# A change to a kernel

A Trainium2 kernel in raw Bass. Each change is traced through the code before it is run; then its result is given, and at the end why.

## The inputs

From the reference program:

~~~python
kernel_name = 'mk_adj_preln_d2_adj_256_f80b5d'
_drawn_inputs = setup_inputs
def setup_inputs(seed: int = 0):
    np.random.seed(seed)
    _w = jnp.asarray
    def _rec_inputs():
        import jax
        import jax.numpy as jnp
        _gk = jax.random.key(seed)
        x = -0.0005146 + 1 * jax.random.normal(jax.random.fold_in(_gk, 1), (8, 2048, 256), jnp.float32)
        _a = jax.random.bernoulli(jax.random.fold_in(_gk, 2), 0.0078125, (8, 2048, 2048))
        adj = _a.astype(jnp.int32)
        return x, adj
    x, adj = _rec_inputs()
    def _L0_gnn_setup():
        import jax, jax.numpy as jnp
        import numpy as np
        B, N, C, OUT, S = (4, 2048, 256, 256, 25)
        DENSITY = 0.008
        key = jax.random.key(seed)
        kA, kX, kW = jax.random.split(key, 3)
        A = jax.random.bernoulli(kA, DENSITY, (B, N, N)).astype(jnp.int32)
        X = jax.random.normal(kX, (B, N, C), dtype=jnp.float32)
        W = jax.random.normal(kW, (2 * C, OUT), dtype=jnp.float32) * np.float32(1.0 / np.sqrt(2 * C))
        b = jnp.zeros((OUT,), dtype=jnp.float32)
        return {'A': A, 'X': X, 'W': W, 'b': b}
    _L0_gnn_all = _L0_gnn_setup()
    _L0_gnn_in = {k: v for k, v in _L0_gnn_all.items() if k in ('W', 'b', )}
    del _L0_gnn_all
    def _L1_gnn_setup():
        import jax, jax.numpy as jnp
        import numpy as np
        B, N, D = (8, 1024, 256)
        H, HO = (4, 64)
        T = 5
        NEG = -1000000000.0
        EPS = 1e-06
        key = jax.random.key(seed)
        ks = jax.random.split(key, 6)
        nodes_embed = jax.random.normal(ks[0], (B, N, D), dtype=jnp.float32)
        node_adj = jax.random.randint(ks[1], (B, N, N), 0, T + 1)
        W = jax.random.normal(ks[2], (H, D, HO), dtype=jnp.float32) * (1.0 / np.sqrt(D))
        a_src = jax.random.normal(ks[3], (H, T, HO), dtype=jnp.float32) * 0.1
        a_dst = jax.random.normal(ks[4], (H, T, HO), dtype=jnp.float32) * 0.1
        bias = jnp.zeros((H, HO), dtype=jnp.float32)
        ln_gamma = jnp.ones((H, HO), dtype=jnp.float32)
        ln_beta = jnp.zeros((H, HO), dtype=jnp.float32)
        return {'nodes_embed': nodes_embed, 'node_adj': node_adj, 'W': W, 'a_src': a_src, 'a_dst': a_dst, 'bias': bias, 'ln_gamma': ln_gamma, 'ln_beta': ln_beta}
    _L1_gnn_all = _L1_gnn_setup()
    _L1_gnn_in = {k: v for k, v in _L1_gnn_all.items() if k in ('W', 'a_src', 'a_dst', 'bias', 'ln_gamma', 'ln_beta', )}
    del _L1_gnn_all
    return {
        "x": x,
        "adj": adj,
        "L0_gnn_W": _L0_gnn_in["W"],
        "L0_gnn_b": _L0_gnn_in["b"],
        "L1_gnn_W": _L1_gnn_in["W"],
        "L1_gnn_a_src": _L1_gnn_in["a_src"],
        "L1_gnn_a_dst": _L1_gnn_in["a_dst"],
        "L1_gnn_bias": _L1_gnn_in["bias"],
        "L1_gnn_ln_gamma": _L1_gnn_in["ln_gamma"],
        "L1_gnn_ln_beta": _L1_gnn_in["ln_beta"],
    }
def setup_inputs(seed=0):
    import zlib
    import numpy as np
    out = dict(_drawn_inputs(seed))
    spreads = {'L0_gnn_b': (0.0, 0.1),
     'L1_gnn_bias': (0.0, 0.1),
     'L1_gnn_ln_gamma': (1.0, 0.2),
     'L1_gnn_ln_beta': (0.0, 0.1)}
    factors = {'L1_gnn_a_src': 5.538, 'L1_gnn_a_dst': 2.91}
    for name, (base, spread) in spreads.items():
        noise = np.random.default_rng([zlib.crc32(name.encode()), seed]).standard_normal(out[name].shape)
        drawn = base * np.exp(spread * noise) if base else spread * noise
        out[name] = jnp.asarray(drawn.astype(out[name].dtype))
    for name, factor in factors.items():
        out[name] = (out[name] * factor).astype(out[name].dtype)
    return out
~~~

## The kernel

This version passes the check below. Parts that the changes do not touch are left out, as marked.

~~~python
from contextlib import ExitStack
import numpy as np
import concourse.bass as bass
from concourse import mybir
ALU = mybir.AluOpType
ACT = mybir.ActivationFunctionType
AX_X = mybir.AxisListType.X
F32 = mybir.dt.float32
BF16 = mybir.dt.bfloat16
I32 = mybir.dt.int32
U32 = mybir.dt.uint32
P = 128
B, N, C = 8, 2048, 256
S = 25
H, E = 4, 64
T = 5
NT = N // P
# ... lines 18 to 27 left out
V = 2 * E + 2
# ... lines 29 to 32 left out
NQ = NT // Q
NB = B * NT
UNITS = B * NQ * H
D, DR = 7, 4
AHEAD, BEHIND = 3, 2
FACTORS, VALUES, EDGES = NT + 2, NT + 3, NT + 4
VOFF = 5
STEPS = range(-1, UNITS + EDGES + 2)
class Chain:
# ... lines 42 to 50 left out
    def ready(self):
        free(self.eng, self.sem, self.last)
# ... lines 53 to 55 left out
def free(eng, sem, n):
    if n > 0:
        eng.wait_ge(sem, n)
def over(ap, axis, shape):
    return ap.unsqueeze(axis).to_broadcast(shape)
def graph_layers(nc, x, adj, w0, b0, w1, a_src, a_dst, bias1, gamma1, beta1, c_ident, c_bits, c_base, c_bit, c_ofs, out):
    with ExitStack() as ctx:
# ... lines 63 to 80 left out
        table = scratch("table", (B * ROWS, C))
        maskT_d = scratch("maskT_d", (B, NT, P, NT, P), BF16)
        x1_d = scratch("x1_d", (B, NT, P, C))
        hp_d = scratch("hp_d", (B, NT, P, H * (E + 1)))
        src_d = scratch("src_d", (B, H, N))
        table_g = table.rearrange("(b r) c -> b r c", b=B)
# ... lines 87 to 147 left out
        eBB = sb("eBB", [P, NT, H, 2])
# ... lines 149 to 151 left out
        vf = [flat[:, i * H * V:(i + 1) * H * V].rearrange("p (a v) -> p a v", v=V) for i in range(3)]
# ... lines 153 to 162 left out
        zero_b = hq[0:B].rearrange("p t h v -> p (t h v)")[:, 0:C]
        hpl = [sb(f"hpl{i}", [P, H, E + 1]) for i in range(4)]
# ... lines 165 to 201 left out
        dT_ps, dd_ok, db_ps, exp_in, exp_ok = sem("dT_ps"), sem("dd_ok"), sem("db_ps"), sem("exp_in"), sem("exp_ok")
        hpl_in = [sem(f"hpl_in{i}") for i in range(4)]
        whole_ok, first_ok, rest_ok, second_ok, val_ok = (sem("whole_ok"), sem("first_ok"), sem("rest_ok"),
                                                          sem("second_ok"), sem("val_ok"))
# ... lines 206 to 222 left out
        def tile_at(k):
            return k if 0 <= k < NB else None
        def unit_at(u):
            return u if 0 <= u < UNITS else None
        def batch_at(j, offset):
            b, rest = divmod(j - offset, NT)
            return b if rest == 0 and 0 <= b < B else None
        def value_at(j, s, offset):
            b, t = divmod((j - VALUES) * NT + s - VOFF - offset, NT * NT)
            return b * NT + t if t < NT and 0 <= b < B else None
        def table_quarter(j, s, offset):
            g = j * NT + s - offset
            if g < 0:
                c, rest = divmod(g + NT, NT // NQ)
            else:
                c, rest = divmod(g, NT // 2)
                c += NQ
            return c if rest == 0 and 0 <= c < B * NQ else None
# ... lines 241 to 267 left out
        def whole_run(block):
            @block.sync
            def _(sp):
# ... lines 271 to 287 left out
                def load_adj(k, hf):
                    free(sp, mask_ok, 2 * k + hf - 1)
                    sp.dma_start(adj_h[hf][:], adj[k // NT, k % NT * P:(k % NT + 1) * P, hf * (N // 2):(hf + 1) * (N // 2)])\
                      .then_inc(adj_in[hf], 16)
                def load_hx(k):
                    b, r = divmod(k, NT)
                    if r == 0:
                        wait_table(sp, b)
                    free(sp, x1_out[k % 4], k // 4 * 16)
                    free(sp, h1_ok, k - 3)
# ... lines 298 to 305 left out
                def store_projected(k):
                    b, r = divmod(k, NT)
# ... lines 308 to 310 left out
                def load_values(n):
                    b, t = divmod(n, NT)
# ... lines 313 to 315 left out
                    free(sp, whole_ok, n - 3)
                    sp.dma_start(hpl[n % 4][:].rearrange("p h v -> p (h v)"), hp_d[b, t]).then_inc(hpl_in[n % 4], 16)
                def load_mask(q, t):
                    k = q * Q + t
                    sp.wait_ge(mT_out[k % 2], (k // 2 + 1) * 16)
                    free(sp, gt_used, (q - 1) * H * NT)
                    sp.dma_start(maskq[q % 2][:, t], maskT_d[k // NT, k % NT]).then_inc(maskq_in[q % 2], 16)
                def load_src(u):
                    b, q, h = u // (NQ * H), u // H % NQ, u % H
                    if u % (NQ * H) == 0:
                        for stored in e_out:
                            sp.wait_ge(stored, (b + 1) * NT // 2 * 16)
                    free(sp, relu_ok, (u - 1) * NT)
                    sp.dma_start(srcb[h % 2][:], src_d[b, h, q * Q * P:(q + 1) * Q * P].partition_broadcast(P))\
                      .then_inc(srcb_in[h % 2], 16)
                def load_x1(q):
                    b, r = divmod(q, NQ)
                    if q == 0:
                        wait_table(sp, B - 1)
                    if r == 0:
                        for stored in x1_out:
                            sp.wait_ge(stored, (b + 1) * NT // 4 * 16)
                    free(sp, out_st[q % 2], q // 2 * 16)
                    sp.dma_start(outq[q % 2][:], x1_d[b, r * Q:(r + 1) * Q].rearrange("t p c -> p t c")).then_inc(xq_in, 16)
                def load_projected(q):
                    b, r = divmod(q, NQ)
                    if q == 0:
                        sp.wait_ge(zero_out, 16)
                    free(sp, hq_used, q * H)
                    sp.dma_start(hq[:].rearrange("p t h v -> p t (h v)"),
                                 hp_d[b, r * Q:(r + 1) * Q].rearrange("t p c -> p t c")).then_inc(hq_in, 16)
                def store_out(q):
                    b, r = divmod(q, NQ)
                    sp.wait_ge(unit_done, (q + 1) * H)
                    sp.dma_start(out[b, r * Q * P:(r + 1) * Q * P, :].rearrange("(t p) c -> p t c", p=P), outq[q % 2][:])\
                      .then_inc(out_st[q % 2], 16)
                def rows_of(ap, c):
                    g, q = divmod(c, NQ)
                    return ap[g, q * Q * P:(q + 1) * Q * P, :].rearrange("(t p) c -> p t c", p=P)
                def load_x0(c):
                    free(sp, x0_out[c % 2], c // 2 * 16)
                    sp.dma_start(x0[c % 2][:], rows_of(x, c)).then_inc(x0_in[c % 2], 16)
                def store_table(c):
                    sp.wait_ge(x0_relu, (c + 1) * Q)
                    sp.dma_start(rows_of(table_g, c), x0[c % 2][:]).then_inc(x0_out[c % 2], 16)
                for j in STEPS:
                    i = j + 1
                    for s in range(NT):
                        c = table_quarter(j, s, 8)
                        if c is not None:
                            store_table(c)
                        c = table_quarter(j, s, 0)
                        if c is not None:
                            load_x0(c)
                        if j == -1 and s == 0:
                            load_small()
                            for hf in range(2):
                                load_adj(0, hf)
                        if j == -1 and s == 5:
                            load_weights()
                            sp.wait_ge(const_ok, 2)
                            sp.dma_start(table_g[:, N, :], zero_b).then_inc(zero_out, 16)
                        if s == 0 and tile_at(i - 4) is not None:
                            store_projected(i - 4)
                        if value_at(j, s, -3) is not None:
                            load_values(value_at(j, s, -3))
                        q, r = divmod(j - (EDGES - Q), H)
                        if s in (4, 10) and r < 2 and 0 <= q < B * NQ:
                            load_mask(q, 2 * r + s // 10)
                        if s == 1 and unit_at(j - EDGES + 1) is not None:
                            load_src(j - EDGES + 1)
                        u = unit_at(j - EDGES)
                        if s == 2 and u is not None and u % H == 0:
                            load_x1(u // H)
                        if s in (4, 8) and tile_at(i + 1) is not None:
                            load_adj(i + 1, s // 8)
                        v = unit_at(j - EDGES - 2)
                        if s == 6 and v is not None and v % H == H - 1:
                            store_out(v // H)
                        if s == 7 and tile_at(i - 3) is not None:
                            store_x1(i - 3)
                        if s == 9 and u is not None and u % H == 0:
                            load_projected(u // H)
                        if s == 11 and tile_at(i) is not None:
                            store_mask(i)
                        if s == 12 and tile_at(i - 1) is not None:
                            load_hx(i - 1)
                for stored in out_st:
# ... lines 404 to 409 stand in the diff
                    if k % NT == 0:
                        wait_table(pool, b)
                    pool.wait_ge(idx_ok, k + 1)
                    for g in range(NR):
                        free(pool, red_ok, 2 * ((k - 1) * NR + g + 1) if k else 0)
                        for i, s in enumerate(GROUPS[g]):
                            pool.indirect_dma_start(
# ... lines 417 to 422 stand in the diff
                link = Chain(dve, dve_c, fresh=True).link
                top, rows, norm, quarter = (Chain(dve, dve_c) for _ in range(4))
                def first_neighbours(k, piece):
                    top.ready()
                    if piece == 0:
                        dve.wait_ge(keys_ok, k + 1)
                        top.done(v.scalar_tensor_tensor(key[:], kps[:, 0:NG], 0.0, base[:], ALU.is_gt, ALU.mult))
                    elif piece == 1:
                        v.tensor_tensor(key[:], key[:], kps[:, 0:NG], ALU.add).then_inc(bytes_ok, 1)
                        dve.wait_ge(bytes_ok, k + 1)
                    elif piece < 9:
                        r, replace = divmod(piece - 2, 2)
                        eight = k32[:, 8 * r:8 * r + 8]
                        if replace:
                            top.done(v.match_replace(out=key[:], in_to_replace=eight, in_values=key[:], imm_value=0.0))
                        else:
                            top.done(v.max(eight, key[:]))
                    elif piece == 9:
                        top.done(v.tensor_copy(ki[:], k32[:, 0:S]))
                    elif piece == 10:
                        v.tensor_scalar(b8[:], ki[:], 8, 3, ALU.logical_shift_right, ALU.logical_shift_left)
                        top.done(v.tensor_tensor(an[:], over(ki[:], 2, [P, S, GB]), over(bitc[:], 1, [P, S, GB]),
                                                 ALU.bitwise_and))
                    elif piece == 11:
                        top.done(v.tensor_tensor(cand[:].rearrange("p (s g) -> p s g", s=S), over(b8[:], 2, [P, S, GB]),
                                                 over(ofsc[:], 1, [P, S, GB]), ALU.subtract))
                    elif piece == 12:
                        top.done(v.scalar_tensor_tensor(cand[:], an[:].rearrange("p s g -> p (s g)"), 0.0,
                                                        cand[:], ALU.is_gt, ALU.mult))
                    elif piece < 20:
                        r, replace = divmod(piece - 13, 2)
                        eight = c32[:, 8 * r:8 * r + 8]
                        if replace:
                            top.done(v.match_replace(out=cand[:], in_to_replace=eight, in_values=cand[:], imm_value=0.0))
                        else:
                            top.done(v.max(eight, cand[:]))
                    else:
                        v.tensor_scalar(idx[k % 2][:], c32[:, 0:S], -1.0, float(k // NT * ROWS + N), ALU.mult, ALU.add)\
                         .then_inc(idx_ok, 1)
                        if k == 0:
                            top.done(v.tensor_copy(degmin[:], c32[:, 0:1]))
                        else:
                            top.done(v.tensor_tensor(degmin[:], degmin[:], c32[:, 0:1], ALU.min))
                def take_max(k, g, half):
                    if half == 0:
                        for s in GROUPS[g]:
                            dve.wait_ge(g_in[s], (k + 1) * 16)
                    c = slice(half * P, (half + 1) * P)
                    v.tensor_reduce(part[:, g, c], gath[g][:, :, c].rearrange("p s c -> p c s"), AX_X, ALU.max)\
                     .then_inc(red_ok, 1)
                def whole_max(k):
                    dve.wait_ge(red_ok, (k + 1) * 2 * NR)
                    v.tensor_tensor(agg[:], part[:, 0, :], part[:, 1, :], ALU.max).then_inc(agg_ok, 1)
                def residual_norm(k, piece):
                    if piece == 0:
                        dve.wait_ge(lin_ok, k + 1)
                        wait_hx(dve, k)
                        v.scalar_tensor_tensor(x1[k % 4], kps[:, NG:2 * NG], 0.0, hx[k % 4][:, 1, :],
                                               ALU.max, ALU.add).then_inc(x1_ok, 1)
                    elif piece == 1:
                        dve.wait_ge(x1_ok, k + 1)
                        norm.done(v.bn_stats(st1[:], x1[k % 4]))
                    elif piece == 2:
                        norm.ready()
                        v.bn_aggr(mv1[:], st1[:]).then_inc(var1_ok, 1)
                    elif piece == 3:
                        dve.wait_ge(root1_ok, k + 1)
                        norm.done(v.reciprocal(rs1[:, 0:1], rs1[:, 0:1]))
                    else:
                        norm.ready()
                        v.scalar_tensor_tensor(rs1[:, 1:2], mv1[:, 0:1], -1.0, rs1[:, 0:1], ALU.mult, ALU.mult)\
                         .then_inc(ln1_ok, 1)
                def norm_quarter(c, piece):
                    r = rs0[c % 2]
                    quarter.ready()
                    if piece == 0:
                        dve.wait_ge(x0_in[c % 2], (c // 2 + 1) * 16)
                        for t in range(Q):
                            ins = v.bn_stats(st0[:, t, :], x0[c % 2][:, t, :])
                        quarter.done(ins)
                    elif piece == 1:
                        free(dve, x0_norm, c)
                        for t in range(Q):
                            ins = v.bn_aggr(mv0[:, t, :], st0[:, t, :])
                        quarter.done(ins)
                    elif piece == 2:
                        v.tensor_copy(r[:], mv0[:, :, 1]).then_inc(x0_var, 1)
                    elif piece == 3:
                        dve.wait_ge(x0_root, c + 1)
                        quarter.done(v.reciprocal(r[:], r[:]))
                    else:
                        v.scalar_tensor_tensor(nm0[c % 2][:], mv0[:, :, 0], -1.0, r[:], ALU.mult, ALU.mult)\
                         .then_inc(x0_norm, 1)
                def factors(b, piece):
                    e = b % 2
                    s2, d2 = sd2[:, :, 0:H], sd2[:, :, H:2 * H]
                    if piece == 0:
                        dve.wait_ge(hp_ok, 3 * (b + 1) * NT)
                        link(v.tensor_copy(sd2[:], sd[:]))
                        dve.sem_inc(sd_ok, 1)
                        v.tensor_scalar(kd[e][:], d2, BIG, None, ALU.mult)
                        link(v.tensor_scalar(negd[:], d2, -1.0, None, ALU.mult))
                        v.tensor_reduce(dmm[:, 0:H], d2.rearrange("p t h -> p h t"), AX_X, ALU.max)
                        v.tensor_reduce(dmm[:, H:2 * H], negd[:].rearrange("p t h -> p h t"), AX_X, ALU.max).then_inc(dd_ok, 1)
                    elif piece == 1:
                        dve.wait_ge(dT_ps, b + 1)
                        link(v.tensor_reduce(drow[:], cps[0:2 * H, 0:P], AX_X, ALU.max))
                        v.tensor_scalar(ddiag[:], ident[0:2 * H, 0:2 * H], drow[:, 0:1], None, ALU.mult).then_inc(dd_ok, 1)
                    elif piece == 2:
                        dve.wait_ge(db_ps, b + 1)
                        link(v.tensor_copy(dmax[:], cps[:, P:P + 2 * H]))
                        dmx = over(dmax[:, 0:H], 1, [P, NT, H])
                        free(dve, exp_ok, 4 * b)
                        v.tensor_tensor(tmpz[:], d2, dmx, ALU.subtract).then_inc(exp_in, 1)
                        link(v.tensor_tensor(tmpn[:], s2, dmx, ALU.add))
                        link(v.tensor_scalar(tmpp[:], tmpn[:], 0.0, None, ALU.max))
                        v.tensor_scalar(tmpn[:], tmpn[:], 0.0, None, ALU.min).then_inc(exp_in, 1)
                    else:
                        link(v.tensor_reduce(gtmp[:, 0:1], dmax[:], AX_X, ALU.max))
                        link(v.tensor_scalar(gtmp[:, 0:1], gtmp[:, 0:1], 1.0e18, None, ALU.is_le))
                        link(v.tensor_tensor(good[:, 0:1], good[:, 0:1], gtmp[:, 0:1], ALU.min))
                        link(v.tensor_tensor(gtmp[:], dmax[:, 0:H], dmax[:, H:2 * H], ALU.add))
                        link(v.tensor_scalar(gtmp[:], gtmp[:], RANGE, None, ALU.is_le))
                        link(v.tensor_reduce(gtmp[:, 0:1], gtmp[:], AX_X, ALU.min))
                        link(v.tensor_tensor(good[:, 2:3], good[:, 2:3], gtmp[:, 0:1], ALU.min))
# ... lines 548 to 560 stand in the diff
                        dve.wait_ge(second_ok, n + 1)
                        v.tensor_tensor(o[:, :, 2, :], vt, o[:, :, 1, :], ALU.subtract).then_inc(val_ok, 1)
                def unit_edges(n):
                    u, jt = divmod(n, NT)
                    q = u // H
                    if jt == 0:
                        dve.wait_ge(maskq_in[q % 2], (q // 2 + 1) * 16 * Q)
                    dve.wait_ge(relu_ok, n + 1)
                    free(dve, gt_used, n + 1 - D)
                    v.tensor_tensor(gt[n % D][:].rearrange("p (t r) -> p t r", t=Q),
                                    rb[n % DR][:].rearrange("p (t r) -> p t r", t=Q),
                                    maskq[q % 2][:, :, jt, :], ALU.min).then_inc(gt_ok, 1)
                def each(ap, n=E):
                    return over(ap, 2, [P, Q, n])
                def halves(ap):
                    return ap.rearrange("p (b h) v -> p b h v", h=2)
                def unit_rows(u, piece):
                    b, q, h = u // (NQ * H), u // H, u % H
                    t4 = slice(q % NQ * Q, (q % NQ + 1) * Q)
                    tail = u >= UNITS - NQ * H
                    rows.ready()
                    gs = sums[u % 2]
                    if piece == 0:
                        dve.wait_ge(gt_used, (u + 1) * NT)
                        rows.done(v.tensor_tensor(halves(graw[:]), gs[:, :, :, 0:E + 1], halves(each(eA[b % 2][:, t4, h], E + 1)),
                                                  ALU.mult))
                    elif piece == 1:
                        dve.wait_ge(mraw_ok, u + 1)
                        v.tensor_tensor(halves(f0[:]), halves(mraw[u % 2][:]), gs[:, :, :, E + 1:V], ALU.subtract).then_inc(acc_used, 1)
                    elif piece == 2:
                        dve.wait_ge(acc_used, u + 1)
                        rows.done(v.tensor_tensor(f0[:], f0[:], each(eA1[b % 2][:, t4, h], E + 1), ALU.mult))
                    elif piece == 3:
                        rows.done(v.tensor_tensor(f0[:], f0[:], graw[:], ALU.add))
                    elif piece == 4:
                        rows.done(v.tensor_scalar(rden[:], f0[:, :, E], 1.0e-37, None, ALU.max))
                    elif piece == 5:
                        rows.done(v.reciprocal(rden[:], rden[:]))
                    elif piece == 6:
                        rows.done(v.tensor_tensor(f1[:], f0[:, :, 0:E], each(rden[:]), ALU.mult))
                    elif piece == 7:
                        rows.done(v.tensor_tensor(f1[:], f1[:], over(bias_b[:, h, :], 1, [P, Q, E]), ALU.add))
                    elif piece == 8:
                        dve.wait_ge(hq_in, (q + 1) * 16)
                        v.scalar_tensor_tensor(f1[:], f1[:], 0.0, hq[:, :, h, 0:E], ALU.max, ALU.add)\
                         .then_inc(hq_used, 1)
                    elif piece == 9:
                        if tail:
                            dve.wait_ge(hq_used, u + 1)
                            link(v.tensor_reduce(msum[:], f1[:], AX_X, ALU.add))
                        else:
                            dve.wait_ge(msum_ok, (u + 1) * Q)
                        v.tensor_scalar(negm[:], msum[:], -1.0 / E, None, ALU.mult).then_inc(negm_ok, 1)
                    elif piece == 10:
                        dve.wait_ge(root2_ok, u + 1)
                        rows.done(v.reciprocal(var[:], var[:]))
                    elif piece == 11:
                        v.tensor_tensor(nm2[:], negm[:], var[:], ALU.mult).then_inc(nm2_ok, 1)
                    elif piece == 12:
                        if tail:
                            dve.wait_ge(nm2_ok, u + 1)
                            link(v.tensor_tensor(f1[:], f1[:], each(var[:]), ALU.mult))
                            link(v.tensor_tensor(f1[:], f1[:], each(nm2[:]), ALU.add))
                        else:
                            dve.wait_ge(app_ok, (u + 1) * Q)
                        rows.done(v.tensor_tensor(f1[:], f1[:], over(gamma_b[:, h, :], 1, [P, Q, E]), ALU.mult))
                    elif piece == 13:
                        rows.done(v.tensor_tensor(f1[:], f1[:], over(beta_b[:, h, :], 1, [P, Q, E]), ALU.add))
                    else:
                        dve.wait_ge(xq_in, (q + 1) * 16)
                        o = outq[q % 2][:, :, h * E:(h + 1) * E]
                        v.tensor_tensor(o, f1[:], o, ALU.add).then_inc(unit_done, 1)
                TOP = {s: (2 * s, 2 * s + 1) for s in range(0, 10)} | {10: (20, None)}
                ROWS_AT = {4: (0, 1), 5: (2, 3), 6: (4, 5), 7: (6, 7), 8: (8, None), 12: (9, None)}
                LATE = {0: 10, 1: 11, 4: 12, 5: 13, 6: 14}
                NORM = {7: (0,), 8: (1,), 9: (2,), 11: (3,), 12: (4,)}
                MAXES = {5: (0, 0), 6: (0, 1), 13: (1, 0), 14: (1, 1)}
                def preamble():
                    v.memset(ones[:], 1.0).then_inc(const_ok, 1)
                    v.memset(zero_b, 0.0).then_inc(const_ok, 1)
                    v.memset(minus1[:], -1.0)
                    v.memset(odd[:], 0.0)
                    v.memset(good[:], 1.0)
                    for i in range(2):
                        v.memset(hps[i][:, :, E:E + 1], 1.0)
                    v.memset(epsc[:, 0:1], EPS0)
                    v.memset(epsc[:, 1:2], EPS1).then_inc(const_ok, 1)
                    dve.wait_ge(const_in, 16 * 5)
                    v.tensor_copy(identb[:], ident[:]).then_inc(const_ok, 1)
                def attention_weights():
                    dve.wait_ge(weight_in, 16 * 9)
                    for k in range(2):
                        w = r1[:, k, 0:C].rearrange("p (h e) -> p h e", h=H)
                        for j, a in enumerate((asrc, adst)):
                            link(v.tensor_tensor(wa_tmp, w, a, ALU.mult))
                            link(v.tensor_reduce(r1[:, k, C + H * j:C + H * j + H], wa_tmp, AX_X, ALU.add))
                    dve.sem_inc(r1_ok, 1)
                def whole_checks(b):
                    if b == B - 1:
                        top.ready()
                        link(v.tensor_scalar(degmin[:], degmin[:], 0.0, None, ALU.is_gt))
                        link(v.tensor_tensor(good[:, 1:2], good[:, 1:2], degmin[:], ALU.min))
                    dve.wait_ge(mT_ok, 2 * (b + 1) * NT)
                    link(v.tensor_reduce(gtmp[:, 0:2], chk[b % 2][:], AX_X, ALU.add))
                    link(v.tensor_scalar(gtmp[:, 0:1], gtmp[:, 0:1], -float(NT * N), None, ALU.add))
                    link(v.scalar_tensor_tensor(gtmp[:, 0:1], gtmp[:, 1:2], -8.0, gtmp[:, 0:1], ALU.mult, ALU.add))
                    link(v.tensor_tensor(odd[:], odd[:], gtmp[:, 0:1], ALU.add))
                preamble()
                for j in STEPS:
                    i = j + 1
                    for s in range(NT):
                        for piece in range(5):
                            c = table_quarter(j, s, 2 + piece)
                            if c is not None:
                                norm_quarter(c, piece)
                        if j == 1 and s == 8:
                            attention_weights()
                        ta, tb = TOP.get(s, (None, None))
                        ra, rb_ = ROWS_AT.get(s, (None, None))
                        u0, u1, u2 = (unit_at(j - EDGES - d) for d in range(3))
                        if u0 is not None:
                            unit_edges(u0 * NT + s)
                        if tile_at(i - 1) is not None and ta is not None:
                            first_neighbours(i - 1, ta)
                        if u1 is not None and ra is not None:
                            unit_rows(u1, ra)
                        if u2 is not None and s in LATE:
                            unit_rows(u2, LATE[s])
                        for piece in NORM.get(s, ()):
                            if tile_at(i - 3) is not None:
                                residual_norm(i - 3, piece)
                        if tile_at(i - 1) is not None and tb is not None:
                            first_neighbours(i - 1, tb)
                        if u1 is not None and rb_ is not None:
                            unit_rows(u1, rb_)
                        if tile_at(i - 2) is not None and s in MAXES:
                            take_max(i - 2, *MAXES[s])
                        if tile_at(i - 2) is not None and s == 15:
                            whole_max(i - 2)
# ... lines 700 to 706 stand in the diff
                        whole_checks(i // NT - 1)
            @block.tensor
            def _(pe):
                mm, turn = nc.tensor.matmul, nc.tensor.transpose
                def turn_activations(k):
                    pe.wait_ge(agg_ok, k + 1)
                    wait_hx(pe, k)
                    free(pe, hp_ok, 3 * k)
                    for i in range(2):
                        turn(cps[:, i * P:(i + 1) * P], hx[k % 4][:, 0, i * P:(i + 1) * P], ident[:])
                    for i in range(2):
                        ins = turn(cps[:, (2 + i) * P:(3 + i) * P], agg[:, i * P:(i + 1) * P], ident[:])
                    ins.then_inc(hT_ps, 1)
                def turn_mask(k, hf):
                    m = 2 * k + hf
                    pe.wait_ge(mask_ok, m + 1)
                    free(pe, mT_ok, m)
                    for i in range(NT // 2):
                        ins = turn(tps[:, i * P:(i + 1) * P], mask_h[hf][:, i * P:(i + 1) * P], identb[:])
                    ins.then_inc(turn_ok, 1)
                def dense0(k):
                    pe.wait_ge(hT_ok, k + 1)
                    free(pe, x1_ok, k)
                    free(pe, bytes_ok, min(k + 3, NB))
                    o = kps[:, NG:2 * NG]
                    for i in range(4):
                        mm(o, hT[:, i, :], w0_sb[:, i, :], start=(i == 0), stop=False)
                    mm(o, ones[0:1, :], b0_sb[:], start=False, stop=True).then_inc(lin_ok, 1)
                def group_bytes(k):
                    pe.wait_ge(mT_ok, 2 * k + 2)
                    free(pe, x1_ok, k - 2)
                    free(pe, bytes_ok, k)
                    for t in range(NT):
                        ins = mm(kps[:, t * GPT:(t + 1) * GPT], mT[k % 2][:, t, :], bits_w[:], start=True, stop=True)
                    ins.then_inc(keys_ok, 1)
                def turn_h1(k):
                    pe.wait_ge(h1_ok, k + 1)
                    b = batch_at(k + 2, FACTORS)
                    if b is not None:
                        pe.wait_ge(exp_in, 2 * b + 1)
                    for i in range(2):
                        ins = turn(cps[:, i * P:(i + 1) * P], h1[:, i * P:(i + 1) * P], ident[:])
                    ins.then_inc(h1T_ps, 1)
                def project1(k):
                    pe.wait_ge(h1T_ok, k + 1)
                    if k == 0:
                        pe.wait_ge(r1_ok, 1)
                    for i in range(2):
                        mm(cps[:, 0:W1N], h1T[:, i, :], r1[:, i, :], start=(i == 0), stop=(i == 1))
                    for i in range(2):
                        ins = mm(cps[0:H, 3 * P:4 * P], r1[:, i, C:C + H], h1T[:, i, :], start=(i == 0), stop=(i == 1))
                    ins.then_inc(hp_ps, 1)
                def factors(b, piece):
                    if piece == 0:
                        pe.wait_ge(dd_ok, 2 * b + 1)
                        free(pe, hT_ok, min((b + 1) * NT + 1, NB))
                        turn(cps[0:2 * H, 0:P], dmm[:], ident[:]).then_inc(dT_ps, 1)
                    else:
                        pe.wait_ge(dd_ok, 2 * b + 2)
                        mm(cps[:, P:P + 2 * H], ones[0:2 * H, :], ddiag[:], start=True, stop=True).then_inc(db_ps, 1)
                def unit_edges(n):
                    u, jt = divmod(n, NT)
                    h = u % H
                    pe.wait_ge(gt_ok, n + 1)
                    if jt == 0:
                        free(pe, acc_used, u - 1)
                    for t in range(Q):
                        o = acc[u % 2][:, t // 2, t % 2 * V:(t % 2 + 1) * V]
                        for part in range(K3):
                            ins = mm(o, gt[n % D][:, t * P:(t + 1) * P], val[:, jt * H + h, part, :],
                                     start=(jt == 0 and part == 0 and t % 2 == 0), stop=(jt == NT - 1 and part == K3 - 1),
                                     skip_group_check=True)
                    ins.then_inc(gt_used, 1)
                def unit_masked(u, t):
                    q, h, w = u // H, u % H, E + 1
                    if t == 0:
                        pe.wait_ge(maskq_in[q % 2], (q // 2 + 1) * 16 * Q)
                        if u % (NQ * H) == 0:
                            pe.wait_ge(val_ok, u + NT)
                        free(pe, mraw_ok, u)
# ... lines 787 to 824 left out
            def _(act):
# ... lines 826 to 829 left out
                def make_mask(k, hf):
                    m = 2 * k + hf
                    act.wait_ge(adj_in[hf], (k + 1) * 16)
                    free(act, turn_ok, m - 1)
                    a.activation(mask_h[hf][:], adj_h[hf][:], ACT.Square, bias=minus1[:, 0:1], scale=4.0,
                                 accum_out=chk[k // NT % 2][:, 0, m % (2 * NT):m % (2 * NT) + 1]).then_inc(mask_ok, 1)
                def mask_out(k, hf):
                    m = 2 * k + hf
                    act.wait_ge(turn_ok, m + 1)
                    if hf == 0:
                        free(act, mT_out[k % 2], k // 2 * 16)
# ... lines 841 to 852 left out
                def projected_out(k):
                    act.wait_ge(hp_ps, k + 1)
                    free(act, hp_out[k % 2], k // 2 * 16)
                    free(act, e_out[k % 2], k // 2 * 16)
                    free(act, sd_ok, k // NT)
# ... lines 858 to 868 left out
                def factors(b, piece):
                    act.wait_ge(exp_in, 2 * b + piece + 1)
                    if piece == 0:
                        free(act, whole_ok, b * NT)
                        a.activation(eBB[:, :, :, 0], tmpz[:], ACT.Exp).then_inc(exp_ok, 1)
                        a.activation(eBB[:, :, :, 1], tmpz[:], ACT.Exp, scale=SLOPE).then_inc(exp_ok, 1)
                    else:
                        a.activation(eA[b % 2][:], tmpn[:], ACT.Exp, scale=1.0 - SLOPE).then_inc(exp_ok, 1)
                        a.activation(eA1[b % 2][:], tmpp[:], ACT.Exp, scale=SLOPE - 1.0).then_inc(exp_ok, 1)
                def values(n, part_of):
                    t = n % NT
                    act.wait_ge(rest_ok if part_of else whole_ok, n + 1)
# ... lines 881 to 883 left out
                    a.copy(val[:, t * H:(t + 1) * H, part_of, :], vf[n % 3]).then_inc(second_ok if part_of else first_ok, 1)
                def masked_out(u):
                    act.wait_ge(macc_ok, u + 1)
                    free(act, acc_used, u - 1)
                    a.copy(mraw[u % 2][:].rearrange("p t v -> p (t v)"), macc[:, 0:Q * (E + 1)]).then_inc(mraw_ok, 1)
                def unit_signs(n):
                    u, jt = divmod(n, NT)
# ... lines 891 to 893 left out
                    free(act, gt_ok, n + 1 - DR)
# ... lines 895 to 912 left out
                for j in STEPS:
                    i = j + 1
                    for s in range(NT):
# ... lines 916 to 918 left out
                        for offset, piece in ((4, table_root), (7, table_rows)):
                            c = table_quarter(j, s, offset)
# ... lines 921 to 952 left out
        def direct_attention():
# ... lines 954 to 971 left out
            with nc.Fori(0, B) as b:
                with nc.Block() as block:
# ... lines 974 to 984 left out
                    def _(dve):
                        link = Chain(dve, dve_c, fresh=True).link
                        dve.wait_ge(gen_in, 48)
                        for t in range(NT):
                            for i in range(2):
                                hv = hpg[:, t, :, 0:E]
                                for y in range(T):
                                    ins = nc.vector.tensor_tensor(prod[:, :, y, :], hv, a_all[i][:, :, y, :], ALU.mult)
# ... lines 993 to 1008 left out
                with nc.Fori(0, NT) as k:
                    with nc.Block() as block:
                        @block.sync
                        def _(sp):
# ... lines 1013 to 1016 left out
                            for n in range(H * T):
                                free(sp, dst_used, n - 1)
# ... lines 1019 to 1023 left out
                        def _(dve):
# ... lines 1025 to 1027 left out
                            for h in range(H):
                                free(dve, pT_ps, 4 * h)
                                for t in range(T):
# ... lines 1031 to 1034 left out
                                    link(v.scalar_tensor_tensor(term[:] if t else wgt[:], adjg[:], float(t + 1), term[:],
                                                                ALU.is_equal, ALU.mult))
                                    if t:
                                        link(v.tensor_tensor(wgt[:], wgt[:], term[:], ALU.add))
                                link(v.scalar_tensor_tensor(wgt[:], wgt[:], SLOPE, wgt[:], ALU.mult, ALU.max))
                                link(v.tensor_scalar(term[:], adjg[:], 0.0, NEG, ALU.is_equal, ALU.mult))
                                link(v.tensor_tensor(wgt[:], wgt[:], term[:], ALU.add))
                                link(v.tensor_reduce(mx[:], wgt[:], AX_X, ALU.max))
                                v.tensor_scalar(mx[:], mx[:], -1.0, None, ALU.mult).then_inc(w_ok, 1)
# ... lines 1044 to 1046 left out
                                link(v.tensor_scalar(one[:], ops[:, 0:E], den[:, 0:1], None, ALU.mult))
# ... lines 1048 to 1054 left out
                                link(v.tensor_scalar(one[:], one[:], mv[:, 0:1], root[:, 0:1], ALU.subtract, ALU.mult))
                                link(v.tensor_tensor(one[:], one[:], gamma_b[:, h, :], ALU.mult))
# ... lines 1057 to 1061 left out
                        def _(act):
                            for h in range(H):
# ... lines 1064 to 1066 left out
                                for g in range(4):
                                    act.wait_ge(pT_ps, 4 * h + g + 1)
                                    free(act, o_ps, h)
# ... lines 1070 to 1073 left out
                        def _(pe):
                            for h in range(H):
                                pe.wait_ge(p_ok, h + 1)
                                for g in range(4):
                                    free(pe, pT_ok, 4 * (h - 1) + g + 1)
# ... lines 1079 to 1125 left out
def kernel(**inputs):
# ... lines 1127 to 1134 left out
    args.append(nc.dram_tensor("out", (B, N, C), F32, kind="ExternalOutput").ap())
# ... lines 1136 to 1138 left out
~~~

## The check

Each version is built for the chip and then run in the instruction-level simulator with its race detector on. The run must end, and the outputs must be finite and agree with the reference within bounds. A version can fail by a data race, a semaphore race, a deadlock, NaN or inf, wrong values, a read of memory that it has not written, or a refusal by the build. The simulator fills memory that was never written with NaN and refuses most reads of bytes that still belong to an earlier tile.

## Change 1, to the kernel above

~~~diff
--- before.py
+++ after.py
@@ -404,6 +404,14 @@
                     sp.wait_ge(stored, B * NQ // 2 * 16)
             @block.gpsimd
             def _(pool):
+                def whole_values(n):
+                    b, t = divmod(n, NT)
+                    vt = vf[n % 3]
+                    pool.wait_ge(hpl_in[n % 4], (n // 4 + 1) * 16)
+                    pool.wait_ge(exp_ok, 4 * (b + 1))
+                    free(pool, val_ok, n - 2)
+                    nc.gpsimd.tensor_tensor(vt.rearrange("p h (i e) -> p h i e", i=2), over(hpl[n % 4][:], 2, [P, H, 2, E + 1]),
+                                            over(eBB[:, t], 3, [P, H, 2, E + 1]), ALU.mult).then_inc(whole_ok, 1)
                 pool.wait_ge(zero_out, 16)
                 for k in range(NB):
                     b = k // NT
@@ -417,6 +425,11 @@
                                 out=gath[g][:, i, :], out_offset=None, in_=table[0:(b + 1) * ROWS],
                                 in_offset=bass.IndirectOffsetOnAxis(ap=idx[k % 2][:, s:s + 1], axis=0),
                             ).then_inc(g_in[s], 16)
+                            vb, rest = divmod(k - VALUES + 1, NT)
+                            if rest == 0 and 0 <= vb < B and s % 3 != 2 and s < 24:
+                                whole_values(vb * NT + s // 3 * 2 + s % 3)
+                for n in range((B - 1) * NT, NB):
+                    whole_values(n)
             @block.vector
             def _(dve):
                 v = nc.vector
@@ -548,13 +561,7 @@
                 def values(n, piece):
                     t = n % NT
                     vt, o = vf[n % 3], val[:, t * H:(t + 1) * H]
-                    if piece == 0:
-                        dve.wait_ge(hpl_in[n % 4], (n // 4 + 1) * 16)
-                        free(dve, val_ok, n - 2)
-                        dve.wait_ge(exp_ok, 4 * (n // NT + 1))
-                        v.tensor_tensor(vt.rearrange("p h (i e) -> p h i e", i=2), over(hpl[n % 4][:], 2, [P, H, 2, E + 1]),
-                                        over(eBB[:, t], 3, [P, H, 2, E + 1]), ALU.mult).then_inc(whole_ok, 1)
-                    elif piece == 1:
+                    if piece == 1:
                         dve.wait_ge(first_ok, n + 1)
                         v.tensor_tensor(vt, vt, o[:, :, 0, :], ALU.subtract).then_inc(rest_ok, 1)
                     else:
@@ -700,7 +707,7 @@
                         b = batch_at(j, FACTORS)
                         if b is not None and s in (3, 6, 8, 9):
                             factors(b, (3, 6, 8, 9).index(s))
-                        for piece, offset in ((2, 2), (1, 1), (0, -1)):
+                        for piece, offset in ((2, 2), (1, 1)):
                             if value_at(j, s, offset) is not None:
                                 values(value_at(j, s, offset), piece)
                     if i % NT == 0 and NT <= i <= NB:
~~~

### Trace

1. Hunks in order.
 - Pool gains `whole_values(n)`: it reads `hpl[n % 4]` and `eBB[:, t]`, writes `vf[n % 3]`, waits `hpl_in`, `exp_ok`, `val_ok`, and increments `whole_ok`.
 - The Pool gather loop gains up to one call after each gather; a tail loop after it covers n = (B-1)*NT to NB-1.
 - The vector engine's `values` loses piece 0 with its three waits.
 - The vector schedule loses the entry `(0, -1)`.

2. Which gathers carry calls? NT = 16, VALUES = 19, NB = 128. `divmod(k - VALUES + 1, NT)` has rest 0 at k = 18, 34, ..., 114, giving vb = 0 to 6. For vb = 7, k would be 130, past the loop; the tail covers n = 112 to 127. Within a tile, s runs over 0, 1, 3, 4, ..., 21, 22, and `s // 3 * 2 + s % 3` gives 0, 1, 2, 3, ..., 14, 15. Each n is therefore produced exactly once, in ascending order if `GROUPS` lists s in ascending order. The definition of `GROUPS` is left out.

3. Operand legality. `hpl` is `sb(..., [P, H, E + 1])`, `eBB` is an SBUF tile, and `vf` is a view of `flat`, whose declaration is left out. The removed vector instruction used the same shapes: [128, 4, 2, 65] for both inputs and the output, with V = 130 = 2*65. The Trainium skill's GPSIMD page forbids PSUM operands; the printed inputs are not PSUM. The multiply is an elementwise operation that this engine offers, each core on its own 16 partitions.

4. Are the removed waits carried over? Piece 0 had `hpl_in` at (n // 4 + 1)*16, `val_ok` at n - 2 and `exp_ok` at 4*(n // NT + 1). The Pool copy has all three with the same numbers. The consumer in piece 1 waits `first_ok`, which the scalar engine's copy increments. The reuse of `vf[n % 3]` is covered: `val_ok` at n - 2 means value n - 3 has passed its piece 2, the last reader of that slot. The data dependencies close.

5. What now stands between gathers on Pool? Its waits are in program order, so a wait inside `whole_values` holds every later gather of the tile. Take tile k = 18, vb = 0, with s ascending. After gather 0 comes n = 0; after 1, n = 1; after 3, n = 2: `free` with n - 2 <= 0 adds no `val_ok` wait. After gather 4 comes n = 3, and `free(pool, val_ok, n - 2)` becomes a wait for `val_ok` >= 1. Gather 5 is issued only after it.

6. Can n = 0 begin? It needs `exp_ok` >= 4. The vector `factors(0, ...)` runs at j = FACTORS = 18, s = 3, 6, 8, 9, and piece 2 at s = 8 raises `exp_in`. Tile 18's indices come from `first_neighbours(i - 1, 20)` at j = 18, s = 10, so the exponentials are requested before Pool reaches the tile. `hpl` for n = 0 is loaded by SP at offset -3: (j - 19)*16 + s - 5 + 3 = 0, so j = 19, s = 2. Some SP and scalar lines are left out; nothing printed stops this start.

7. When does `val_ok` reach 1? The increment is in piece 2 of `values`, at offset 2: (j - 19)*16 + s - 7 = 0, so j = 19, s = 7. Piece 1 of n = 0 comes at j = 19, s = 6. Both are on the vector queue, after whatever that queue holds for j = 19, s = 5.

8. What does the vector queue hold at j = 19, s = 5? `take_max(i - 2, *MAXES[s])` with i = 20 is `take_max(18, 0, 0)`. With half = 0 it executes `for s in GROUPS[g]: dve.wait_ge(g_in[s], (k + 1) * 16)`, that is g_in >= 304 for every neighbour of group 0 of tile 18. This is the tile whose gathers carry the calls. Could the increments come from elsewhere? The gather is the only printed `then_inc(g_in[s], 16)`, once per tile and neighbour; tile 17 leaves 18*16 = 288.

9. Does the circle close? With ascending groups of about half of 25 entries, group 0 includes gathers beyond 4. Pool waits in n = 3 for `val_ok` 1, produced at j = 19, s = 7 on the vector engine. The vector engine waits at j = 19, s = 5 for gather 5 and later, which sit behind that Pool wait. The Trainium skill's PSUM page gives the VectorE and GpSimdE queues as strict FIFO, so neither passes its wait.

10. Does this rest on the hidden contents of `GROUPS`? Suppose group 0 ended at neighbour 4 or before. Then `take_max(18, 1, 0)` at j = 19, s = 13 waits for all of group 1. By then only slots 7 to 12 have run piece 2, so `val_ok` is at most 6, or 7 if slot 13's value call came earlier in the slot; the printed order puts it after. n = 15, called after gather 22, needs `val_ok` >= 13, first reached at (j - 19)*16 + s = 19, so j = 20, s = 3. Gathers 23 and 24 lie behind it in ascending order. The circle forms at s = 13 instead. An even/odd split also stops: gather 4 calls n = 3 with gathers 6 and up behind it.

11. Was it absent before? Formerly piece 0 sat on the vector queue, at j = 19 from s = 4, in step with pieces 1 and 2; Pool's gathers waited only on `idx_ok` and `red_ok`, both from earlier vector slots. `red_ok` for k = 18, g = 0 needs 2*(17*2 + 1) = 70, given by `take_max(17, 0, ...)` at j = 18, s = 5 and 6. The new edge from `val_ok` to a gather is the only one pointing to a later slot.

12. Remaining places. For the tail, n = 112 onward runs after all gathers, so no gather waits behind it and it would progress. `load_values` on SP waits `whole_ok` n - 3, which covers the previous reader of `hpl[n % 4]`, so Pool reads are ordered there. The scalar `free(act, whole_ok, b * NT)` still orders the rewrite of `eBB` after the Pool reads.

13. Weighing: operands and data edges close, and no earlier race appears in the printed lines. The cycle between Pool's `val_ok` wait and the vector engine's `g_in` waits in tile 18 does not depend on timing. The forecast is that the run stops in batch 0's values with Pool and the vector engine waiting on each other.

Verdict before the run: it deadlocks (chance of passing: 4 in 100).

### Result

The version deadlocked.

~~~text
DeadlockException: Deadlock detected!
simulate(): machine quiescent with 7 timeline(s) still parked — deadlock:
  Core 0: PL waits for DVE, DVE waits for PL.
  The program has branches, so an instruction said to be still to come may never run.
  Core 0: PL is stuck at I-4698 (TensorTensor, kernel.py:413): val_ok (Sem189) is 0 and must be >= 1. DVE I-16125 (TensorTensor, kernel.py:569) would add 1, but comes 12 instructions after I-16106, where DVE is stuck; 127 more instructions would add to it.
  Core 0: DVE is stuck at I-16106 (EventSemaphore, just before kernel.py:484): g_in5 (Sem133) is 288 and must be >= 304. PL I-4701 (DMACopy, kernel.py:424) would add 16, but comes 2 instructions after I-4698, where PL is stuck; 109 more instructions would add to it.
  Core 0: PE is stuck at I-38980 (EventSemaphore, just before kernel.py:732): mask_ok (Sem123) is 41 and must be >= 42. ACT I-98053 (Activation, kernel.py:841) would add 1, but comes 6 instructions after I-98043, where ACT is stuck; 214 more instructions would add to it.
  Core 0: SP is stuck at I-497 (DMACopy, kernel.py:305): x1_ok (Sem158) is 17 and must be >= 18. DVE I-16121 (TensorScalarPtr, kernel.py:493) would add 1, but comes 10 instructions after I-16106, where DVE is stuck; 110 more instructions would add to it.
  Core 0: ACT is stuck at I-98043 (TensorCopy, kernel.py:891): rest_ok (Sem187) is 0 and must be >= 1. DVE I-16116 (TensorTensor, kernel.py:566) would add 1, but comes 7 instructions after I-16106, where DVE is stuck; 127 more instructions would add to it.
~~~

## Trying a fix

Step 9 names this circle. PL is stuck in `whole_values(3)` with `val_ok` 0 and 1 needed; DVE is stuck in `take_max(18, 0, 0)` with `g_in5` at 288 and 304 needed. Tile 18's gathers must all precede the value calls, which must still precede tile 19's gathers.

~~~diff
--- before.py
+++ after.py
@@ -426,7 +426,8 @@
                                 in_offset=bass.IndirectOffsetOnAxis(ap=idx[k % 2][:, s:s + 1], axis=0),
                             ).then_inc(g_in[s], 16)
-                            vb, rest = divmod(k - VALUES + 1, NT)
-                            if rest == 0 and 0 <= vb < B and s % 3 != 2 and s < 24:
-                                whole_values(vb * NT + s // 3 * 2 + s % 3)
+                    vb, rest = divmod(k - VALUES + 1, NT)
+                    if rest == 0 and 0 <= vb < B:
+                        for n in range(vb * NT, (vb + 1) * NT):
+                            whole_values(n)
                 for n in range((B - 1) * NT, NB):
                     whole_values(n)
~~~

Tile 18's gathers need vector events up to j = 18, s = 14. Value 15 then needs `val_ok` 13, raised at j = 20, s = 3, before `take_max(19, 0, 0)` at j = 20, s = 5 needs tile 19's gathers. Later batches repeat this after 16 tiles, and the tail covers batch 7. The margin is two slots. The risk is a left-out scalar wait, or a race on `flat` that the first stop hid. Chance of passing: 88 in 100.

The patched version passed the check.

The pass confirms that moving the calls behind the tile's gather loop cures the stop; the patched version was not run on a chip. Two uses of "must" in the cause are too strong. The failing run passed n = 0 to 2 between gathers, and gather 0 of tile 19 needs `idx_ok` 20, given at j = 19, s = 10, so it could precede n = 15. The patch gives up interleaving values with gathers.

## Why change 1 failed

The rule comes from the code and the message: two in-order streams deadlock when each waits for an increment that the other has queued behind its own wait. Before the change, piece 0 sat on the vector queue, so no Pool gather stood behind a value's wait. A chip would hang too (not run); the Trainium skill's hang page names unsatisfiable semaphore waits as a cause.

The trace in hindsight. The forecast before the first run was right, and steps 5 to 9 decided it.

Step 11 is false in "the only one pointing to a later slot". SP stands at I-497 waiting for `x1_ok` >= 18, which `residual_norm(17, 0)` gives at j = 19, s = 7; likely this is `store_x1(17)`. `load_values(6)` follows on SP at s = 8, so n = 6's `hpl_in` wait, after gather 9, was a second edge from a later slot. The patched version removes it as well, since n = 6 now follows all of tile 18's gathers.

Its "waited only on `idx_ok` and `red_ok`" is also too strong: the printed Pool code waits `zero_out` before the loop and calls `wait_table(pool, b)` where `k % NT == 0`. Tile 18 itself has neither, so the verdict is not touched.

Steps 2, 9 and 10 worked around the unprinted `GROUPS`. The failing run settles that gather 5 is in the awaited group, so step 10's first alternative falls away. The patched version does not depend on where the groups divide, because no value call stands between a tile's gathers.

To carry over. When waiting compute is moved into another in-order queue, such as the one that issues the gathers here, check for each call that the instruction raising the awaited count does not itself come behind a wait for anything issued behind the call. Here the vector slot that raises the count has to come before the slot that waits for any gather behind the call. Include waits that reach back through a third engine's loads.
